# A change to a kernel

A Trainium2 kernel in Tile. Each change is traced through the code before it is run; then its result is given, and at the end why.

## The inputs

From the reference program:

~~~python
kernel_name = 'mk_prb_d1_jaxref_r4_4aa810'
~~~

The reference program's inputs, by name, type and shape:

~~~text
L0_attn_hidden_states: float32 [4, 1024, 512]
L0_attn_Wq: float32 [512, 2048]
L0_attn_bq: float32 [2048]
L0_attn_Wcmp: float32 [512, 1]
L0_attn_bcmp: float32 [1]
L0_attn_Wk: float32 [512, 128]
L0_attn_bk: float32 [128]
L0_attn_Wv: float32 [512, 128]
L0_attn_bv: float32 [128]
L0_attn_Wlk: float32 [512, 2048]
L0_attn_blk: float32 [2048]
L0_attn_Wlv: float32 [512, 2048]
L0_attn_blv: float32 [2048]
L0_attn_qn_w: float32 [128]
L0_attn_kn_w: float32 [128]
L0_attn_Wo: float32 [2048, 512]
L0_attn_bo: float32 [512]
L0_ffn_input2: float32 [512, 512]
L0_ffn_scale: float32 []
L0_ffn_scale1: float32 []
~~~

## The kernel

This version passes the check below.

~~~python
import math
from contextlib import ExitStack
import numpy as np
import concourse.bass as bass
import concourse.tile as tile
from concourse import mybir
from concourse.bass import ds, ts
from concourse.masks import make_identity
from concourse._compat import with_exitstack
F32 = mybir.dt.float32
BF16 = mybir.dt.bfloat16
U32 = mybir.dt.uint32
AF = mybir.ActivationFunctionType
ALU = mybir.AluOpType
AX = mybir.AxisListType
P = 128
D = 128
RATIO = 4
ROPE = 64
HALF = ROPE // 2
BLK = 32
NB = P // BLK
EPS_LN = 1e-5
EPS_RMS = 1e-6
NEG = -1e30
TAKEN = 3e38
TAKEN_FROM = 1e38
FP8_MIN_NORMAL = 2.0**-6
FP8_OVERFLOW = 1.1 * 2.0**119
@with_exitstack
def kernel_body(
    ctx: ExitStack,
    tc: tile.TileContext,
    hidden: bass.AP,
    Wq: bass.AP,
    bq: bass.AP,
    Wcmp: bass.AP,
    bcmp: bass.AP,
    Wk: bass.AP,
    bk: bass.AP,
    Wv: bass.AP,
    bv: bass.AP,
    Wlk: bass.AP,
    blk: bass.AP,
    Wlv: bass.AP,
    blv: bass.AP,
    qn_w: bass.AP,
    kn_w: bass.AP,
    Wo: bass.AP,
    bo: bass.AP,
    input2: bass.AP,
    scale: bass.AP,
    scale1: bass.AP,
    rope: bass.AP,
    rows: bass.AP,
    out: bass.AP,
):
    nc = tc.nc
    B, S, HID = hidden.shape
    NH = Wq.shape[1] // D
    KK = HID // P
    NCH = S // P
    NU = NH // 2
    NE = P // RATIO
    NT = B * NCH
    NN = NT * NU
    assert S // RATIO <= 2 * P and NU == 8 and HID == 512
    const = ctx.enter_context(tc.tile_pool(name="const", bufs=1))
    work = ctx.enter_context(tc.tile_pool(name="work", bufs=2))
    dram = ctx.enter_context(tc.tile_pool(name="dram", bufs=2, space=bass.MemoryType.DRAM))
    psum = ctx.enter_context(tc.tile_pool(name="psum", bufs=2, space=bass.MemoryType.PSUM))
    def blocks(v):
        return v.rearrange("p (b i) -> p b i", i=BLK)
    def scratch(name, shape=(P, 512), dtype=F32):
        return work.tile(list(shape), dtype, tag="scratch", name=name, bufs=2)
    def pp(name):
        return psum.tile([P, 512], F32, tag="pp", name=name, bufs=2)
    ctx.enter_context(tc.manual_schedule())
    x_tiles, angles = {}, {}
    def load_x(t, purpose, extra=False):
        b, c = divmod(t, NCH)
        if extra:
            xt = scratch(f"x_{purpose}_{t}")
        else:
            xt = work.tile([P, HID], F32, tag="x", name=f"x_{purpose}_{t}")
        nc.sync.dma_start(xt, hidden[b, ts(c, P), :])
        x_tiles[purpose, t] = xt
    def load_angles(t):
        c = t % NCH
        cs = work.tile([P, ROPE], F32, tag="cs", name=f"cs_{t}")
        nc.sync.dma_start(cs, rope[ts(c, P), :])
        angles[t] = cs
    def load_entry_angles(half):
        cse = work.tile([P, ROPE], F32, tag="cse", name="cse", bufs=1)
        nc.sync.dma_start(
            cse, rope.rearrange("(n r) f -> n r f", r=RATIO)[ts(half, P), RATIO - 1, :]
        )
        return cse
    wqk_sb = [const.tile([P, KK, 512], F32, name=f"wqk_{u}") for u in range(NU)]
    wlv_sb = [const.tile([P, KK, 256], F32, name=f"wlv_{u}") for u in range(NU)]
    wo_sb = [const.tile([P, 2, HID], F32, name=f"wo_{u}") for u in range(NU)]
    def load_wqk(u, engine):
        for i, w in enumerate((Wq, Wlk)):
            engine.dma_start(
                wqk_sb[u][:, :, ts(i, 256)], w[:, ts(u, 256)].rearrange("(k p) n -> p k n", p=P)
            )
    def load_wlv(u, engine):
        engine.dma_start(wlv_sb[u], Wlv[:, ts(u, 256)].rearrange("(k p) n -> p k n", p=P))
    def load_wo(u, engine):
        engine.dma_start(wo_sb[u], Wo[ts(u, 256), :].rearrange("(h p) n -> p h n", p=P))
    wkv_sb = const.tile([P, KK, 2 * D], F32, name="wkv_sb")
    wcmp_sb = const.tile([P, HID], F32, name="wcmp_sb")
    bias_f = work.tile([P, 1024], F32, tag="probT", name="bias_f", bufs=1)[0:BLK, 0:512]
    bkv_sb = const.tile([P, 2 * D], F32, name="bkv_sb")
    norm_w = const.tile([P, 2, D], F32, name="norm_w")
    bcmp_sb = const.tile([P, 1], F32, name="bcmp_sb")
    scales = const.tile([P, 2], F32, name="scales")
    blv_n = work.tile([P, 2, P], F32, tag="cT", name="blv_n", bufs=1)[0:NH, 0, :]
    load_x(0, "norm")
    nc.vector.memset(bias_f, 0.0)
    nc.scalar.dma_start(bias_f[0:NU, 0:256], bq.rearrange("(u n) -> u n", u=NU))
    nc.scalar.dma_start(bias_f[0:NU, 256:512], blk.rearrange("(u n) -> u n", u=NU))
    load_wqk(0, nc.sync)
    nc.scalar.dma_start(wcmp_sb, Wcmp.rearrange("f o -> (f o)").partition_broadcast(P))
    load_wqk(1, nc.sync)
    nc.scalar.dma_start(norm_w[:, 0, :], qn_w.partition_broadcast(P))
    nc.scalar.dma_start(norm_w[:, 1, :], kn_w.partition_broadcast(P))
    nc.scalar.dma_start(bcmp_sb, bcmp.partition_broadcast(P))
    nc.sync.dma_start(wkv_sb[:, :, 0:D], Wk.rearrange("(k p) n -> p k n", p=P))
    nc.sync.dma_start(wkv_sb[:, :, D : 2 * D], Wv.rearrange("(k p) n -> p k n", p=P))
    load_wqk(2, nc.sync)
    load_angles(0)
    cse_here = load_entry_angles(0)
    nc.sync.dma_start(bkv_sb[:, 0:D], bk.partition_broadcast(P))
    nc.sync.dma_start(bkv_sb[:, D : 2 * D], bv.partition_broadcast(P))
    load_wlv(0, nc.sync)
    load_x(1, "norm")
    load_wlv(1, nc.sync)
    load_wlv(2, nc.sync)
    load_angles(1)
    def late_loads():
        nc.sync.dma_start(blv_n, blv.rearrange("(h d) -> h d", h=NH))
        nc.sync.dma_start(scales[:, 0:1], scale.partition_broadcast(P))
        nc.sync.dma_start(scales[:, 1:2], scale1.partition_broadcast(P))
    bias_b = const.tile([P, 512], BF16, name="bias_b")
    nc.vector.memset(bias_b, 0.0)
    nhalf = const.tile([P, 4], F32, name="nhalf")
    inv0 = const.tile([P, 1], F32, name="inv0")
    nc.vector.memset(nhalf, -0.5)
    ones = const.tile([P, BLK], F32, name="ones")
    nc.vector.memset(ones, 1.0)
    nc.scalar.activation(inv0, nhalf[:, 0:1], AF.Exp)
    ident = const.tile([P, P], F32, name="ident")
    make_identity(nc, ident)
    inv = const.tile([P, 1], F32, name="inv")
    sel = const.tile([P, NU], BF16, name="sel")
    mask_b = const.tile([P, 2 * P + NE], BF16, name="mask_b")
    bo_sb = const.tile([P, HID], F32, name="bo_sb")
    blvT = const.tile([P, NH], F32, name="blvT")
    def small_constants():
        part = work.tile([P, 1024], F32, tag="probB", name="part", bufs=1).bitcast(BF16)
        part = part[0:BLK, 0:512]
        nc.vector.tensor_copy(bias_b[0:BLK, :], bias_f)
        nc.vector.tensor_tensor(bias_f, bias_f, bias_b[0:BLK, :], ALU.subtract)
        nc.vector.tensor_copy(part, bias_f)
        nc.vector.tensor_copy(bias_b[BLK : 2 * BLK, :], part)
        nc.vector.tensor_tensor(bias_f, bias_f, part, ALU.subtract)
        nc.vector.tensor_copy(bias_b[2 * BLK : 3 * BLK, :], bias_f)
        nc.vector.tensor_tensor(
            sel, ident[:, 0:NU], ident[:, BLK : BLK + NU], ALU.add
        )
        nc.vector.tensor_tensor(
            sel, sel, ident[:, 2 * BLK : 2 * BLK + NU], ALU.add
        )
        nc.vector.tensor_scalar(
            norm_w[:, 0, :], norm_w[:, 0, :], 1.0 / math.sqrt(D), None, ALU.mult
        )
    def masks():
        mask_f = scratch("mask_f")
        nc.gpsimd.memset(mask_f[:, 0 : 2 * P + NE], 0.0)
        for cols, step, base, mult in (
            (ds(0, P), 1, 0, -1),
            (ds(P, P), -1, 0, 1),
            (ds(2 * P, NE), -RATIO, 1 - RATIO, 1),
        ):
            n = NE if step == -RATIO else P
            nc.gpsimd.affine_select(
                out=mask_f[:, cols],
                in_=mask_f[:, cols],
                compare_op=ALU.is_ge,
                fill=NEG,
                base=base,
                pattern=[[step, n]],
                channel_multiplier=mult,
            )
        nc.vector.tensor_copy(mask_b, mask_f[:, 0 : 2 * P + NE])
    def late_constants():
        nc.sync.dma_start(bo_sb, bo.partition_broadcast(P))
        nc.vector.tensor_tensor(inv, scales[:, 0:1], scales[:, 1:2], ALU.mult)
        nc.vector.reciprocal(inv, inv)
        bp = pp("blvT_ps")
        nc.tensor.transpose(bp[:, 0:NH], blv_n, ident[:NH, :NH])
        nc.scalar.activation(blvT, bp[:, 0:NH], AF.Copy, scale=0.5)
    first_row = {}
    def load_first_row(u):
        row = work.tile([P, 1024], F32, tag="probB", name=f"first_row_{u}", bufs=1)[:, 0:512]
        for i, w in enumerate((Wq, Wlk)):
            nc.sync.dma_start(row[:, ts(i, 256)], w[0, ts(u, 256)].partition_broadcast(P))
        first_row[u] = row
    def fold_first_row(u):
        w = wqk_sb[u]
        nc.vector.tensor_tensor(
            w, w, first_row.pop(u).unsqueeze(1).to_broadcast([P, KK, 512]), ALU.subtract
        )
        for i, bias in enumerate((bq, blk)):
            nc.sync.dma_start(
                w[0:1, 0, ts(i, 256)], bias[ts(u, 256)].partition_broadcast(1)
            )
    def quantize(dst, src, scalar, tag, m=None):
        v = scratch(f"qv_{tag}") if tag[0] == "x" else src
        if m is None:
            m = scratch(f"qm_{tag}")
        nc.vector.tensor_scalar(v, src, scalar, None, ALU.mult)
        nc.vector.tensor_scalar(
            m.bitcast(U32), v.bitcast(U32), 0x7F800000, None, ALU.bitwise_and
        )
        nc.vector.tensor_scalar(m, m, FP8_MIN_NORMAL, 1.5 * 2.0**20, ALU.max, ALU.mult)
        nc.gpsimd.tensor_tensor(v, v, m, ALU.add)
        yield
        nc.gpsimd.tensor_tensor(v, v, m, ALU.subtract)
        yield
        nc.gpsimd.tensor_scalar(m, v, FP8_OVERFLOW, 0.0, ALU.mult, ALU.mult)
        yield
        nc.gpsimd.tensor_tensor(dst, v, m, ALU.add)
        yield
    w2_sb = const.tile([P, KK, HID], BF16, name="w2_sb")
    w2_raw = [wo_sb[NU // 2 + k][:, 0, :] for k in range(KK)]
    def round_w2():
        for k in range(KK):
            spare = wo_sb[NU // 2 + k][:, 1, :]
            yield from quantize(w2_sb[:, k, :], w2_raw[k], scales[:, 1:2], f"w2_{k}", spare)
    def rstd_of(ss, n, mul, eps, name):
        r = work.tile([P, 4], F32, tag="rstd", name=name, bufs=4)
        r = r[: ss.shape[0], 0:n]
        nc.gpsimd.tensor_scalar(r, ss, mul, eps, ALU.mult, ALU.add)
        nc.gpsimd.tensor_tensor(r, r, nhalf[: ss.shape[0], 0:n], ALU.pow)
        return r
    def square_sum(acc, src, name):
        junk = work.tile([P, D], BF16, tag="junk", name=f"junk_{name}", bufs=1)
        nc.scalar.activation(junk[: src.shape[0]], src, AF.Square, accum_out=acc)
    def rotate(th, cs, nh, a, name, bb=None):
        p = th.shape[0]
        a = a.rearrange("p (h t f) -> p h t f", h=nh, t=2)
        if bb is None:
            bb = work.tile([p, nh * ROPE], F32, tag="ropeb", name=f"rb_{name}", bufs=1)
        bb = bb.rearrange("p (h t f) -> p h t f", h=nh, t=2)
        x12 = th[:, :, 0:ROPE].rearrange("p h (t f) -> p h t f", t=2)
        def wide(v):
            return v.unsqueeze(1).unsqueeze(1).to_broadcast([p, nh, 2, HALF])
        nc.gpsimd.tensor_tensor(bb, x12, wide(cs[:, HALF:ROPE]), ALU.mult)
        yield
        nc.vector.tensor_tensor(a, x12, wide(cs[:, 0:HALF]), ALU.mult)
        yield
        nc.vector.tensor_tensor(x12[:, :, 0, :], a[:, :, 0, :], bb[:, :, 1, :], ALU.subtract)
        nc.vector.tensor_tensor(x12[:, :, 1, :], a[:, :, 1, :], bb[:, :, 0, :], ALU.add)
    GC = P // NE
    entries = {}
    chunks = {}
    tokens = {}
    pooled = {}
    def chunk_prep(t):
        xt = x_tiles.pop(("norm", t))
        st = work.tile([P, 8], F32, tag="lnst", name=f"lnst_{t}")
        nc.vector.bn_stats(st[:, 0:6], xt)
        nc.vector.bn_aggr(st[:, 6:8], st[:, 0:6])
        r = rstd_of(st[:, 7:8], 1, 1.0, EPS_LN, f"lnr_{t}")
        yield "statistics"
        if t:
            off = work.tile([P, 2], F32, tag="off", name=f"off_{t}")
            nc.gpsimd.tensor_scalar(off[:, 0:1], st[:, 6:7], -1.0, None, ALU.mult)
            nc.scalar.activation(
                xt, xt, AF.Identity, bias=off[:, 0:1], scale=1.0, accum_out=off[:, 1:2]
            )
            nc.gpsimd.tensor_scalar(off[:, 1:2], off[:, 1:2], 1.0 / HID, None, ALU.mult)
            mean = off[:, 1:2]
        else:
            mean = st[:, 6:7]
        yield "mean"
        nc.vector.tensor_scalar(xt, xt, mean, r, ALU.subtract, ALU.mult)
        yield "normalized"
        xb = None
        if t:
            xb = scratch(f"xb_{t}")
            nc.vector.transpose(
                xb.rearrange("p (b k j) -> p b k j", b=NB, k=KK),
                xt.rearrange("p (k b i) -> p b k i", b=NB, k=KK),
            )
            tokens[t] = dram.tile(
                [BLK, NB * KK, NB, BLK], F32, tag="xb", name=f"xb_dram_{t}", bufs=GC + 2
            )
            stores.extend(
                (
                    tokens[t].rearrange("i f a j -> a i f j")[a],
                    xb[ds(a * BLK, BLK)].rearrange("i (f j) -> i f j", j=BLK),
                )
                for a in range(NB)
            )
        else:
            turn_tokens_here(xt)
        yield "turned"
        log = work.tile([P, 1], F32, tag="log", name=f"log_{t}", bufs=1)
        row = work.tile([P, 2, BLK], F32, tag="row", name=f"row_{t}", bufs=1)
        red = work.tile([P, BLK // RATIO], F32, tag="red", name=f"red_{t}", bufs=1)
        products = work.tile([P, HID], F32, tag="kv", name=f"products_{t}", bufs=1)
        nc.vector.scalar_tensor_tensor(
            products, xt, 1.0, wcmp_sb, ALU.mult, ALU.mult, accum_out=log
        )
        yield "logits"
        nc.vector.tensor_scalar(row[:, 0, :], ones, log, bcmp_sb, ALU.mult, ALU.add)
        nc.vector.transpose(row[:, 1, :], row[:, 0, :])
        fours = row[:, 1, :].rearrange("p (n r) -> p n r", r=RATIO)
        def wide(v):
            return v.unsqueeze(2).to_broadcast([P, BLK // RATIO, RATIO])
        nc.vector.tensor_reduce(red, fours, AX.X, ALU.max)
        nc.vector.tensor_tensor(fours, fours, wide(red), ALU.subtract)
        nc.scalar.activation(row[:, 1, :], row[:, 1, :], AF.Exp)
        yield "exponentials"
        nc.vector.tensor_reduce(red, fours, AX.X, ALU.add)
        nc.vector.reciprocal(red, red)
        nc.vector.tensor_tensor(fours, fours, wide(red), ALU.mult)
        if not t:
            add_tokens_here(row)
            return
        yield "weights"
        nc.vector.tensor_tensor(
            xt.rearrange("p (f j) -> p f j", j=BLK),
            xb.rearrange("p (f j) -> p f j", j=BLK),
            row[:, 1:2, :].to_broadcast([P, NB * KK, BLK]),
            ALU.mult,
        )
        yield "weighed"
        few = xb[:, 0:P]
        nc.vector.tensor_reduce(
            few.rearrange("p (b e k) -> p b k e", b=NB, k=KK),
            xt.rearrange("p (b k e r) -> p b k e r", b=NB, k=KK, r=RATIO),
            AX.X,
            ALU.add,
        )
        g, i = divmod(t, GC)
        if g not in pooled:
            pooled[g] = dram.tile([GC, P, P], F32, tag="pooled", name=f"pooled_{g}")
        stores.append((pooled[g][i], few))
        yield "added"
    def add_tokens_here(row):
        few = scratch("few_here")
        nc.gpsimd.memset(few, 0.0)
        nc.vector.transpose(row[:, 0, :], row[:, 1, :])
        wp = pp("weights_here")
        nc.tensor.matmul(
            wp[:, 0:P], row[:, 0, 0:1].to_broadcast([P, P]), ident, start=True, stop=True
        )
        weighed = scratch("weighed_here")
        nc.vector.tensor_tensor(
            weighed.rearrange("p (k s) -> p k s", k=KK),
            chunks[0][0],
            wp[:, 0:P].unsqueeze(1).to_broadcast([P, KK, P]),
            ALU.mult,
        )
        nc.vector.tensor_reduce(
            few[:, 0 : NE * KK].rearrange("p (n k) -> p k n", k=KK),
            weighed.rearrange("p (k n r) -> p k n r", r=RATIO, k=KK),
            AX.X,
            ALU.add,
        )
        few_here.append(few)
        few_here.append(dram.tile([P, P], F32, tag="few_here", name="few_dram", bufs=1))
        nc.sync.dma_start(few_here[1], few[:, 0 : NE * KK])
    few_here = []
    stores = []
    def turn_tokens_here(xt):
        xp = pp("xp")
        for k in range(KK):
            nc.tensor.transpose(xp[:, ts(k, P)], xt[:, ts(k, P)], ident)
        xnT = work.tile([P, KK, P], F32, tag="xnT", name="xnT_0")
        nc.scalar.copy(xnT.rearrange("p k s -> p (k s)"), xp)
        chunks[0] = (xnT, None)
    def fetch_tokens(t):
        xnT = work.tile([P, KK, P], F32, tag="xnT", name=f"xnT_{t}")
        turned = tokens[t].rearrange("i (b k) a j -> b i (k a j)", b=NB)
        for b in range(NB):
            nc.sync.dma_start(
                xnT[ds(b * BLK, BLK)].rearrange("i k s -> i (k s)"), turned[b]
            )
        chunks[t] = xnT, xones[t % 2]
    xones = [const.tile([P, P], F32, name=f"xone_{i}") for i in range(2)]
    def fetch_with_ones(t):
        turned = tokens.pop(t).rearrange("i (b k) a j -> b i k (a j)", b=NB)
        for b in range(NB):
            lo = 0 if b else 1
            nc.sync.dma_start(
                xones[t % 2][b * BLK + lo : (b + 1) * BLK], turned[b, lo:, 0, :]
            )
    def chunk_entries(g, n):
        b, half = divmod(g, NCH // GC)
        if b not in entries:
            entries[b] = (
                work.tile([P, 2 * P], F32, tag="ckT", name=f"ckT_{b}"),
                [work.tile([P, D], F32, tag=f"cv_{i}", name=f"cv_{i}_{b}") for i in range(2)],
            )
        ckT, cv = entries[b]
        if n == 1:
            few = few_here[0]
        else:
            few = work.tile([P, HID], F32, tag="kv", name=f"fewT_{g}_{n}", bufs=1)
            if n < GC:
                nc.gpsimd.memset(few, 0.0)
            if not g:
                nc.sync.dma_start(few[:, 0 : NE * KK], few_here[1])
            turned = pooled[g].rearrange("c (a i) (b x) -> b i (c a) x", a=NB, b=NB)
            lo = 0 if g else 1
            for i in range(NB):
                nc.sync.dma_start(
                    few[ds(i * BLK, BLK), lo * P : n * P].rearrange("i (a x) -> i a x", x=BLK),
                    turned[i][:, lo * NB : n * NB],
                )
        few = few.rearrange("p (n k) -> p n k", k=KK)
        cse = cse_here if n == 1 else load_entry_angles(half)
        yield "A4"
        ep = pp(f"ep_{g}_{n}")
        for k in range(KK):
            nc.tensor.matmul(
                ep[:, 0 : 2 * D],
                few[:, :, k],
                wkv_sb[:, k, :],
                start=(k == 0),
                stop=(k == KK - 1),
            )
        yield "A5"
        kv = work.tile([P, HID], F32, tag="kv", name=f"kv_{g}_{n}", bufs=1)
        spare = kv[:, 2 * D :]
        kv = kv[:, 0 : 2 * D].rearrange("p (h d) -> p h d", h=2)
        nc.vector.tensor_tensor(
            kv.rearrange("p h d -> p (h d)"), ep[:, 0 : 2 * D], bkv_sb, ALU.add
        )
        nc.scalar.copy(cv[half], kv[:, 1, :])
        ess = work.tile([P, 1], F32, tag="ess", name=f"ess_{g}_{n}", bufs=1)
        square_sum(ess, kv[:, 0, :], f"e{g}_{n}")
        er = rstd_of(ess, 1, 1.0 / D, EPS_RMS, f"er_{g}_{n}")
        yield "B5"
        ck = kv[:, 0:1, :]
        nc.vector.scalar_tensor_tensor(
            ck[:, 0, :], ck[:, 0, :], er, norm_w[:, 1, :], ALU.mult, ALU.mult
        )
        rotation = rotate(
            ck, cse, 1, spare[:, 0:ROPE], f"e{g}_{n}", spare[:, ROPE : 2 * ROPE]
        )
        next(rotation)
        next(rotation)
        yield "A6"
        for _ in rotation:
            pass
        yield "B6"
        cp = pp(f"cp_{g}_{n}")
        nc.tensor.transpose(cp[:, 0:P], ck[:, 0, :], ident)
        nc.scalar.copy(ckT[:, ts(half, P)], cp[:, 0:P])
        yield "A7"
    def chunk_eight(t):
        yield
        xt, xnT = x_tiles["sum", t], chunks[t][0]
        x8 = work.tile([P, KK * P], BF16, tag="x8", name=f"x8_{t}", bufs=1)
        src = xnT.rearrange("p k s -> p (k s)")
        yield from quantize(x8, src, scales[:, 0:1], f"x_{t}")
        nc.gpsimd.tensor_tensor(xt, xt, bo_sb, ALU.add)
        yield
        x8 = x8.rearrange("p (k s) -> p k s", k=KK)
        fp = pp(f"fp_{t}")
        for k in range(KK):
            nc.tensor.matmul(
                fp, x8[:, k, :], w2_sb[:, k, :], start=(k == 0), stop=(k == KK - 1)
            )
        yield
        nc.vector.scalar_tensor_tensor(xt, fp, inv, xt, ALU.mult, ALU.add)
    units = {}
    def place(n):
        return divmod(n, NU)
    def queries(n):
        t, u = place(n)
        xnT, xone = chunks[t]
        qp = psum.tile([P, 512], F32, tag="qp", name=f"qp_{n}")
        for k in range(KK):
            nc.tensor.matmul(
                qp,
                xnT[:, k, :] if k or not t else xone,
                wqk_sb[u][:, k, :],
                start=(k == 0),
                stop=(t > 0 and k == KK - 1),
            )
        if not t:
            nc.tensor.matmul(
                qp, sel[:, u : u + 1].to_broadcast([P, P]), bias_b, start=False, stop=True
            )
        ss = work.tile([P, 4], F32, tag="ss", name=f"ss_{n}")
        units[n] = {"qp": qp, "ss": ss}
    def squares(n, heads):
        w = units[n]
        for i in heads:
            square_sum(w["ss"][:, i : i + 1], w["qp"][:, ts(i, D)], f"{n}_{i}")
    def spread(n):
        w = units[n]
        w["r"] = rstd_of(w["ss"], 4, 1.0 / D, EPS_RMS, f"r_{n}")
    def normalize(n):
        w = units[n]
        qp, r = w.pop("qp"), w["r"]
        th = work.tile([P, 4, D], F32, tag="th", name=f"th_{n}", bufs=1)
        for i in range(4):
            nc.vector.scalar_tensor_tensor(
                th[:, i, :],
                qp[:, ts(i, D)],
                r[:, i : i + 1],
                norm_w[:, i // 2, :],
                ALU.mult,
                ALU.mult,
            )
        thb = work.tile([P, NB, 2, 2 * BLK], F32, tag="thb", name=f"thb_{n}", bufs=1)
        spare = thb.rearrange("p b t x -> p (b t x)")[:, 0 : 4 * ROPE]
        w["rotation"] = rotate(th, angles[place(n)[0]], 4, spare, f"{n}")
        next(w["rotation"])
        w["th"], w["thb"] = th, thb
    def go_on_rotating(n):
        next(units[n]["rotation"])
    def end_rotation(n):
        for _ in units[n].pop("rotation"):
            pass
    def by_dma(n):
        return NU <= n < NN - 1
    def turn_keys_here(n):
        w = units[n]
        th = w.pop("th")
        w.pop("thb")
        w["tq"] = tq = pp(f"tq_{n}")
        for i in range(4):
            nc.tensor.transpose(tq[:, ts(i, P)], th[:, i, :], ident)
    def keep_keys(n):
        w = units[n]
        tq = w.pop("tq").rearrange("p (t g a i) -> p t g a i", t=2, g=2, a=NB)
        qT, lkT = key_tiles(n)
        nc.scalar.copy(qT.rearrange("p a (i g) -> p g a i", g=2), tq[:, 0])
        nc.scalar.copy(lkT.rearrange("p a (g i) -> p g a i", g=2), tq[:, 1])
    def key_tiles(n):
        w = units[n]
        qT = work.tile([P, NB, 2 * BLK], F32, tag="qT", name=f"qT_{n}", bufs=2)
        lkT = work.tile([P, NB, 2 * BLK], F32, tag="lkT", name=f"lkT_{n}", bufs=NU + 2)
        w["qT"], w["lkT"] = qT.rearrange("p a (i g) -> p (a i) g", g=2), lkT
        return qT, lkT
    def turn_keys(n):
        w = units[n]
        th = w.pop("th").rearrange("p g (b i) -> p b g i", i=BLK)
        thb = w.pop("thb")
        nc.vector.transpose(
            thb[:, :, 0, :].rearrange("p b (i g) -> p b g i", g=2), th[:, :, 0:2, :]
        )
        nc.vector.transpose(
            thb[:, :, 1, :].rearrange("p b (g i) -> p b g i", g=2), th[:, :, 2:4, :]
        )
        turned = dram.tile([NB, NB, BLK, 4 * BLK], F32, tag="qk", name=f"qk_{n}")
        for a in range(NB):
            nc.sync.dma_start(
                turned[a].rearrange("b j x -> j b x"),
                thb[ds(a * BLK, BLK)].rearrange("p b t x -> p b (t x)"),
            )
        w["turned"] = turned
    def fetch_keys(n):
        w = units[n]
        turned = w.pop("turned").rearrange("a b j (t x) -> t (b j) a x", t=2)
        for tile_, of in zip(key_tiles(n), (0, 1)):
            nc.sync.dma_start(tile_, turned[of])
    def values_of(n):
        t, u = place(n)
        xnT = chunks[t][0]
        vp = pp(f"vp_{n}")
        for k in range(KK):
            nc.tensor.matmul(
                vp[:, 0:256],
                xnT[:, k, :],
                wlv_sb[u][:, k, :],
                start=(k == 0),
                stop=(k == KK - 1),
            )
        units[n]["vp"] = vp
    def keep_values(n):
        w = units[n]
        lv = work.tile([P, 2, D], F32, tag="lv", name=f"lv_{n}", bufs=NU + 2)
        nc.scalar.copy(lv.rearrange("p h d -> p (h d)"), w.pop("vp")[:, 0:256])
        w["lv"] = lv
    probs = [work.tile([P, 512], F32, name=f"prob_{h}", bufs=1) for h in range(2)]
    def columns(n):
        t, _ = place(n)
        c = t % NCH
        lo = 0 if c else P
        m = (c + 1) * NE
        return c, m, ds(lo, 2 * P - lo), ds(2 * P, m)
    def scores(n, h):
        t, _ = place(n)
        c, m, loc, spa = columns(n)
        w = units[n]
        qT, lkT = w["qT"], w["lkT"]
        ckT, _ = entries[t // NCH]
        if not h:
            w["sc"] = psum.tile([P, 2, 512], F32, tag="sc", name=f"sc_{n}", bufs=1)
        sc = w["sc"][:, h, :]
        q = qT[:, :, h]
        if c:
            nc.tensor.matmul(
                blocks(sc[:, 0:P]),
                q,
                units[n - NU]["lkT"][:, :, ds(h * BLK, BLK)],
                start=True,
                stop=True,
            )
        nc.tensor.matmul(
            blocks(sc[:, P : 2 * P]), q, lkT[:, :, ds(h * BLK, BLK)], start=True, stop=True
        )
        nc.tensor.matmul(sc[:, spa], q, ckT[:, 0:m], start=True, stop=True)
    def weigh(n):
        c, m, loc, spa = columns(n)
        w = units[n]
        sc = w.pop("sc")
        top = work.tile([P, 2, 8], F32, tag="top", name=f"top_{n}")
        neg = [
            [
                work.tile([P, 1], F32, tag=f"neg_{h}_{part}", name=f"neg_{h}_{part}_{n}")
                for part in range(2)
            ]
            for h in range(2)
        ]
        tot = work.tile([P, 2, 2], F32, tag="tot", name=f"tot_{n}")
        taken = work.tile([P, 2, 2 * P], BF16, tag="taken", name=f"taken_{n}", bufs=1)
        if n % (NU * NCH) == 0:
            for prob in probs:
                nc.gpsimd.memset(prob[:, 2 * P + NE : 4 * P], 0.0)
        for h in range(2):
            nc.vector.tensor_tensor_reduce(
                sc[:, h, loc],
                sc[:, h, loc],
                mask_b[:, loc],
                -1.0,
                TAKEN,
                ALU.add,
                ALU.min,
                neg[h][0],
            )
        last = sc[:, :, ds(2 * P + m - NE, NE)]
        nc.vector.tensor_tensor(
            last,
            last,
            mask_b[:, 2 * P : 2 * P + NE].unsqueeze(1).to_broadcast([P, 2, NE]),
            ALU.add,
        )
        for h in range(2):
            nc.vector.max(top[:, h, :], sc[:, h, spa])
            nc.vector.tensor_scalar(
                neg[h][1], top[:, h, 0:1], -1.0, 1e29, ALU.mult, ALU.min
            )
            nc.vector.match_replace(taken[:, h, 0:m], top[:, h, :], sc[:, h, spa], TAKEN)
        for h in range(2):
            nc.scalar.activation(
                probs[h][:, loc],
                sc[:, h, loc],
                AF.Exp,
                bias=neg[h][0],
                scale=-1.0,
                accum_out=tot[:, h, 0:1],
            )
            nc.scalar.activation(probs[h][:, spa], sc[:, h, spa], AF.Exp, bias=neg[h][1])
        w.update(tot=tot, taken=taken)
    def settle(n):
        c, m, loc, spa = columns(n)
        w = units[n]
        tot, taken = w["tot"], w.pop("taken")
        for h in range(2):
            nc.vector.scalar_tensor_tensor(
                probs[h][:, spa],
                taken[:, h, 0:m],
                TAKEN_FROM,
                probs[h][:, spa],
                ALU.is_ge,
                ALU.mult,
                accum_out=tot[:, h, 1:2],
            )
        nc.vector.tensor_scalar(tot, tot, 1e-9, None, ALU.max)
        nc.vector.reciprocal(tot, tot)
    def divide(n):
        _, _, loc, spa = columns(n)
        tot = units[n].pop("tot")
        for h in range(2):
            for part, cols in enumerate((loc, spa)):
                nc.scalar.mul(probs[h][:, cols], probs[h][:, cols], tot[:, h, part : part + 1])
    def parts_of(n):
        c, m, _, _ = columns(n)
        return range(0 if c else 1, 3 if m <= P else 4)
    def of_heads(tile_, n):
        g = 2 * len(parts_of(n))
        return tile_[:, 0 : NB * g * BLK].rearrange("p (b g i) -> p b g i", g=g, i=BLK)
    def turn(n):
        parts = parts_of(n)
        g = len(parts)
        pb = work.tile([P, 1024], F32, tag="probB", name=f"probB_{n}", bufs=1)
        pb = of_heads(pb, n)
        for h in range(2):
            prob = probs[h]
            nc.vector.transpose(
                pb[:, :, ds(h * g, g), :],
                prob[:, parts[0] * P : (parts[-1] + 1) * P].rearrange(
                    "p (g b i) -> p b g i", b=NB, i=BLK
                ),
            )
        turned = dram.tile([P, 1024], F32, tag="pr", name=f"pr_{n}")
        turned = turned[:, 0 : NB * 2 * g * BLK]
        nc.sync.dma_start(turned, pb.rearrange("p b g i -> p (b g i)"))
        units[n]["pr"] = turned
    def turn_here(n):
        w, parts = units[n], parts_of(n)
        g = len(parts)
        w["tp"] = []
        for h in range(2):
            prob = probs[h]
            if h and g == 2:
                tp = tp[:, g * P :]
            else:
                tp = pp(f"tp_{n}_{h}")
            for i in range(g):
                nc.tensor.transpose(tp[:, ts(i, P)], prob[:, ts(parts[i], P)], ident)
            w["tp"].append(tp[:, 0 : g * P])
    def keep_turned(n):
        w, g = units[n], len(parts_of(n))
        probT = work.tile([P, 1024], F32, tag="probT", name=f"probT_{n}", bufs=1)
        probT = of_heads(probT, n)
        for h, tp in enumerate(w.pop("tp")):
            nc.scalar.copy(
                probT[:, :, ds(h * g, g), :],
                tp.rearrange("p (g a i) -> p a g i", a=NB, i=BLK),
            )
        w["probT"] = probT
    def fetch(n):
        probT = work.tile([P, 1024], F32, tag="probT", name=f"probT_{n}", bufs=1)
        probT = of_heads(probT, n)
        turned = units[n].pop("pr").rearrange("(a j) (b x) -> b j a x", a=NB, b=NB)
        for b in range(NB):
            nc.sync.dma_start(
                probT[ds(b * BLK, BLK)].rearrange("j a g i -> j a (g i)"), turned[b]
            )
        units[n]["probT"] = probT
    def values(n):
        t, _ = place(n)
        _, cv = entries[t // NCH]
        w, parts = units[n], parts_of(n)
        cp = psum.tile([P, 2, P], F32, tag="ctx", name=f"cp_{n}", bufs=1)
        probT = w.pop("probT")
        for h in range(2):
            for i in parts:
                if i < 2:
                    v = (w if i else units[n - NU])["lv"][:, h, :]
                else:
                    v = cv[i - 2]
                nc.tensor.matmul(
                    blocks(cp[:, h, :]),
                    v,
                    probT[:, :, h * len(parts) + i - parts[0], :],
                    start=(i == parts[0]),
                    stop=(i == parts[-1]),
                )
        w["cp"] = cp
    def keep_context(n):
        _, u = place(n)
        w = units[n]
        cT = work.tile([P, 2, P], F32, tag="cT", name=f"cT_{n}", bufs=1)
        cp = w.pop("cp")
        for h in range(2):
            nc.scalar.activation(
                cT[:, h, :],
                cp[:, h, :],
                AF.Identity,
                bias=blvT[:, 2 * u + h : 2 * u + h + 1],
                scale=0.5,
            )
        w["cT"] = cT
    outs = {}
    def to_output(n):
        t, u = place(n)
        b, c = divmod(t, NCH)
        if u == 0:
            outs[t] = psum.tile([P, HID], F32, tag="out", name=f"op_{t}", bufs=1)
        op, cT = outs[t], units[n].pop("cT")
        for h in range(2):
            nc.tensor.matmul(
                op,
                cT[:, h, :],
                wo_sb[u][:, h, :],
                start=(u == 0 and h == 0),
                stop=(u == NU - 1 and h == 1),
            )
        if u == NU - 1:
            xt = x_tiles.pop(("sum", t))
            nc.vector.tensor_tensor(xt, xt, op, ALU.add)
            nc.sync.dma_start(out[b, ts(c, P), :], xt)
    running = []
    def steps():
        for g in list(running):
            if next(g, running) is running:
                running.remove(g)
    def until(g, step):
        if step:
            for at in g:
                if at == step:
                    break
    def for_unit(n, *todo):
        if 0 <= n < NN:
            for f, *more in todo:
                f(n, *more)
    warm = pp("warm")
    for _ in range(12):
        nc.tensor.matmul(warm, bias_b[:, 0:P], bias_b, start=True, stop=True)
    FIRST_HALF = {6: "statistics", 7: "mean", 0: "logits", 1: "exponentials", 2: "weights", 3: "added"}
    SECOND_HALF = {7: "turned", 2: "weighed"}
    FIRST_HALF_MORE = {2: "statistics", 3: "normalized", 4: "weights", 5: "added"}
    SECOND_HALF_MORE = {2: "mean", 3: "logits", 4: "weighed"}
    ready = {-1: [0], 0: [1], 1: [2, 3], 2: [4, 5], 3: [6, 7]}
    ready.update({t: [t + GC] for t in range(GC, NT - GC)})
    made = {0: (0, 2), 1: (0, 3), 2: (0, GC), 3: (1, 3), 4: (1, GC)}
    made.update({t: ((t + 1) // GC, GC) for t in range(2 * GC - 1, NT - 1, GC)})
    first, rounding = chunk_prep(0), round_w2()
    until(first, "turned")
    small_constants()
    masks()
    for xone in xones:
        nc.vector.memset(xone[0:1], 1.0)
    start = chunk_entries(0, 1)
    regular = extra = None
    for s in range(-3, NN + 2):
        t, u = place(s)
        if u == 6 and t + 1 in ready:
            regular = chunk_prep(ready[t + 1][0])
        if u == 3 and 0 <= t < NT:
            load_x(t, "sum")
        if u == 4 and t in made:
            begun = chunk_entries(*made[t])
            next(begun)
        if u == 5 and t in made:
            running.append(begun)
        if u == 5 and 0 <= t < NT:
            running.append(chunk_eight(t))
        if u == 4 and 0 <= t and t + 1 in ready:
            load_x(ready[t + 1][0], "norm")
        for_unit(s, (scores, 0), (scores, 1))
        for_unit(s - 2, (keep_context,))
        if s < NU - 1:
            for_unit(s + 1, (turn_keys_here,), (keep_keys,))
        for_unit(s, (weigh,))
        for_unit(s + 3, (queries,))
        if s < 0:
            if s == -3:
                for _ in first:
                    pass
            if s == -1:
                until(start, "A7")
        for_unit(s + 2, (normalize,))
        for_unit(s, (settle,))
        for_unit(s, (divide,))
        for_unit(s + 2, (go_on_rotating,), (end_rotation,))
        if by_dma(s):
            turn(s)
        if s + 2 >= NU:
            for_unit(s + 2, (turn_keys,))
        steps()
        host = t if u < 4 else t + 1
        if host in ready:
            until(regular, FIRST_HALF.get(u))
        two = len(ready.get(t, ())) == 2
        if two and u == 2:
            extra = chunk_prep(ready[t][1])
        if two:
            until(extra, FIRST_HALF_MORE.get(u))
        for_unit(s + 3, (squares, (0, 1, 2, 3)), (spread,))
        for_unit(s - 2, (to_output,))
        steps()
        if host in ready:
            until(regular, SECOND_HALF.get(u))
        if two:
            until(extra, SECOND_HALF_MORE.get(u))
        for_unit(s + 1, (values_of,))
        if not by_dma(s):
            for_unit(s, (turn_here,))
        for_unit(s - 1, (values,))
        if by_dma(s):
            fetch(s)
        else:
            for_unit(s, (keep_turned,))
        if s + 2 >= NU:
            for_unit(s + 2, (fetch_keys,))
        for to, what in stores:
            nc.sync.dma_start(to, what)
        stores.clear()
        if u == 2 and 0 <= t < NT - 1:
            fetch_tokens(t + 1)
        if u == 3 and 0 <= t < NT - 1:
            fetch_with_ones(t + 1)
        if two and u == 1:
            load_x(ready[t][1], "norm", True)
        for_unit(s + 1, (keep_values,))
        if s == -2:
            until(start, "B5")
        if 0 <= s < NU:
            fold_first_row(s)
        if 0 <= s + 1 < NU:
            load_first_row(s + 1)
        if s < NU:
            if s == -2:
                late_loads()
            if s == -1:
                late_constants()
                for k in range(KK):
                    nc.sync.dma_start(w2_raw[k], input2[ts(k, P), :])
            if 0 <= s < KK:
                for _ in range(4):
                    next(rounding, None)
            if 3 <= s + 6 < NU:
                load_wqk(s + 6, nc.sync)
            if 3 <= s + 4 < NU:
                load_wlv(s + 4, nc.sync)
            if 0 <= s + 1 < NU:
                load_wo(s + 1, nc.sync)
        if u == 6 and 0 <= t and t + 2 < NT:
            load_angles(t + 2)
        units.pop(s - 1 - NU, None)
_INS = [
    "L0_attn_hidden_states", "L0_attn_Wq", "L0_attn_bq", "L0_attn_Wcmp", "L0_attn_bcmp",
    "L0_attn_Wk", "L0_attn_bk", "L0_attn_Wv", "L0_attn_bv", "L0_attn_Wlk", "L0_attn_blk",
    "L0_attn_Wlv", "L0_attn_blv", "L0_attn_qn_w", "L0_attn_kn_w", "L0_attn_Wo", "L0_attn_bo",
    "L0_ffn_input2", "L0_ffn_scale", "L0_ffn_scale1",
]
_OUTS = [((4, 1024, 512), "float32")]
def _constants(seq):
    freq = np.float32(1.0) / np.float32(10000.0) ** (
        np.arange(HALF, dtype=np.float32) * np.float32(2.0 / ROPE)
    )
    ang = np.arange(seq, dtype=np.float32)[:, None] * freq[None, :]
    rope = np.concatenate([np.cos(ang), np.sin(ang)], axis=1).astype(np.float32)
    r = np.arange(P) % 32
    rows = [(r // 3 == s) for s in range(3)] + [(r % 3 == k) for k in range(3)]
    return {"rope": rope, "rows": np.stack(rows, axis=1).astype(np.float32)}
def kernel(**inputs):
    import concourse.bacc as _bacc
    from concourse.bass_utils import run_bass_kernel_spmd as _run
    nc = _bacc.Bacc("TRN2", target_bir_lowering=False, num_devices=1)
    given = {name: np.ascontiguousarray(inputs[name]).reshape(np.shape(inputs[name]) or (1,)) for name in _INS}
    given.update(_constants(given[_INS[0]].shape[1]))
    arrays, args = {}, []
    for name, a in given.items():
        arrays[f"in_{name}_dram"] = a
        args.append(
            nc.dram_tensor(
                f"in_{name}_dram", a.shape, mybir.dt.from_np(a.dtype), kind="ExternalInput"
            ).ap()
        )
    for i, (shape, dtype) in enumerate(_OUTS):
        dt = mybir.dt.from_np(np.dtype(dtype))
        args.append(nc.dram_tensor(f"out_{i}_dram", shape, dt, kind="ExternalOutput").ap())
    with tile.TileContext(nc) as tc:
        kernel_body(tc, *args)
    r = _run(nc, [arrays], core_ids=[0])
    return r.results[0]["out_0_dram"]
~~~

## The check

Each version is built for the chip and then run in the instruction-level simulator with its race detector on. The run must end, and the outputs must be finite and agree with the reference within bounds. A version can fail by a data race, a semaphore race, a deadlock, NaN or inf, wrong values, a read of memory that it has not written, or a refusal by the build. The simulator fills memory that was never written with NaN and refuses most reads of bytes that still belong to an earlier tile. Tile gives a tile its slot at its first write; tiles of one tag take their slots in the order in which the code first writes them, while other ready work may be reordered; a deadlock over slots is found when the kernel is built.

## Change 1, to the kernel above

~~~diff
--- before.py
+++ after.py
@@ -822,8 +822,8 @@
         nc.tensor.matmul(warm, bias_b[:, 0:P], bias_b, start=True, stop=True)
     FIRST_HALF = {6: "statistics", 7: "mean", 0: "logits", 1: "exponentials", 2: "weights", 3: "added"}
     SECOND_HALF = {7: "turned", 2: "weighed"}
-    FIRST_HALF_MORE = {2: "statistics", 3: "normalized", 4: "weights", 5: "added"}
-    SECOND_HALF_MORE = {2: "mean", 3: "logits", 4: "weighed"}
+    FIRST_HALF_MORE = {2: "statistics", 3: "normalized", 4: "logits", 5: "weights", 6: "added"}
+    SECOND_HALF_MORE = {2: "mean", 4: "exponentials", 5: "weighed"}
     ready = {-1: [0], 0: [1], 1: [2, 3], 2: [4, 5], 3: [6, 7]}
     ready.update({t: [t + GC] for t in range(GC, NT - GC)})
     made = {0: (0, 2), 1: (0, 3), 2: (0, GC), 3: (1, 3), 4: (1, GC)}
~~~

### Trace

1. The diff has one hunk with two dictionaries.
 - `FIRST_HALF_MORE`: u=4 goes from "weights" to "logits", u=5 from "added" to "weights", and u=6 gains "added".
 - `SECOND_HALF_MORE`: u=3 loses "logits", u=4 goes from "weighed" to "exponentials", and u=5 gains "weighed".
 - Only the `extra` generator moves, for t=1, 2, 3. Tags touched: `scratch` (2 bufs), `kv`, `row`, `log`, `red` (1 each), DRAM `xb` and `pooled`. No shape or index changes.

2. Do the labels still follow the yields? The yield order is statistics, mean, normalized, turned, logits, exponentials, weights, weighed, added. The new order is u2 statistics, mean; u3 normalized; u4 logits (through turned), exponentials; u5 weights, weighed; u6 added. It is monotone, so no `until` runs a generator to its end by mistake.

3. Are stored chunks still in time? For t=1 the extra is chunk 3. Its turned blocks are stored at the end of u=4 and its `few` at the end of u=6. `fetch_tokens(3)` runs at t=2, u=2. `made[2] = (0, GC)` reads `pooled[0]` at t=2, u=4. Both come later in the code, so these reads close.

4. `row`, `log`, `red`: does another chunk claim them meanwhile? The regular chunk of host t has its last use of them at u=2, "weighed". The next regular chunk reaches "logits" at the next t, u=0. The extra uses them from u=4 to u=5, so there is no overlap.

5. `kv`, one slot. At t=1, u=4, `next(begun)` writes `fewT_0_3` by memset and DMA. `products` used to be written at u=3, before it; now it is written at u=4, after it. It must wait for the `ep` matmuls traced in the first `steps()` of u=5. Does PE get there?
 - `scores` at u=5 needs `sc` released by u=4's `weigh`, traced before `products`.
 - `queries(s+3)` needs the `qp` normalized at u=4, also before `products`.
 - `ep` can take the `pp` slot of u=3's `vp`, already copied.
 - ScalarE is held at the extra's Exp, but nothing named here needs work behind it.
 This costs a stall; no cycle appears.

6. `scratch`, two slots, at t=1 (s=13 is u=5). `load_x(3, "norm", True)` at u=1 puts the extra's `xt` in one. At u=4 `xb = scratch(f"xb_{t}")` takes the other, freed by the regular chunk's store at the end of u=3. Both are occupied on entering u=5.

7. Who else wants `scratch` at u=5? `running.append(chunk_eight(t))` happens at u=5. The first `steps()` reaches its bare `yield`. The second enters `quantize` with tag "x_1", which makes `qv_x_1` and `qm_x_1`. Their first writes are `nc.vector.tensor_scalar(v, src, scalar, None, ALU.mult)` and the bitwise-and into m, both on VectorE.

8. In the old order, what preceded that point? `until(extra, "added")` sat in u=5's first half, before the second `steps()`. Both readers of `xt` had been issued, so v had its slot. m waited only for the `few` store on the sync queue, a different engine from VectorE, traced at the end of u=5. That closed.

9. In the new order, before the second `steps()` of u=5 the extra has reached only "weights". Still to come on VectorE are the "weighed" multiply, which writes `xt` and reads `xb` (u=5 second half), and the "added" `tensor_reduce`, which reads `xt` and writes `few` inside `xb` (u=6 first half). v's first write needs `xt` or `xb` released. Releasing `xt` needs the reduce; releasing `xb` needs the reduce and then the DMA of `few`. Both need VectorE to go past v's write.

10. Can the order be escaped? The body enters `tc.manual_schedule()`, which points to issue order as written, and the Trainium skill describes VectorE's queue as strict FIFO. With written order kept, v waits for the reduce and the reduce sits behind v on the same engine: a cycle. How far the builder may lift ready VectorE work over a blocked first write is not printed.

11. Do t=2 and t=3 differ? Each has two `ready` entries and a `chunk_eight(t)` at u=5, so the same cycle would recur. The regular chunk's `xb` at u=7 follows the last use of v and m (first `steps()` of u=7), so that place stays sound.

12. Weighing: no race or value change was found; the stores and reads keep their order. The one fault is slot exhaustion of `scratch` at t=1, u=5, with the releasing instructions behind the waiting one on VectorE. It does not depend on timing. The forecast is a slot deadlock, found at build, with a small chance that reordering saves it.

Verdict before the run: it deadlocks (chance of passing: 9 in 100).

### Result

The version deadlocked.

~~~text
DeadlockException: Deadlock detected!
Tile qv_x_1_2020 (needed by I-2022, InstTensorScalarPtr from kernel.py::223) is waiting for a slot of tag 'scratch' of pool 'work' (bufs=2); all of that tag's slots are held by x_norm_3_1552, xb_3_1869.
Tile sc_15_2170 (needed by I-2171, InstMatmult from kernel.py::613) is waiting for a slot of tag 'sc' of pool 'psum' (bufs=1); all of that tag's slots are held by sc_14_2050.
If the tiles on a line above must be live at the same time, raise bufs= for their tag or give some of them another tag.
  line 968, in kernel: with tile.TileContext(nc) as tc:
~~~

## Trying a fix

Step 9 found this: qv_x_1_2020 is v, asking `scratch` (bufs=2) while x_norm_3_1552 and xb_3_1869 await the reduce behind it on VectorE. sc_15_2170, waiting on sc_14_2050, likely follows. Weighing and adding must precede u=5's second `steps()`; a third buffer would cost scarce SBUF.

~~~diff
--- before.py
+++ after.py
@@ -823,6 +823,6 @@
     FIRST_HALF = {6: "statistics", 7: "mean", 0: "logits", 1: "exponentials", 2: "weights", 3: "added"}
     SECOND_HALF = {7: "turned", 2: "weighed"}
-    FIRST_HALF_MORE = {2: "statistics", 3: "normalized", 4: "logits", 5: "weights", 6: "added"}
-    SECOND_HALF_MORE = {2: "mean", 4: "exponentials", 5: "weighed"}
+    FIRST_HALF_MORE = {2: "statistics", 3: "normalized", 4: "logits", 5: "added"}
+    SECOND_HALF_MORE = {2: "mean", 4: "exponentials"}
     ready = {-1: [0], 0: [1], 1: [2, 3], 2: [4, 5], 3: [6, 7]}
     ready.update({t: [t + GC] for t in range(GC, NT - GC)})
~~~

Weights, weighed and added now run in u=5's first half, so v follows the last reader of `x_norm_3`, and m waits only for the store of `few` on the sync queue. The later logits and exponentials remain. The reduce into `few` now follows stores traced at the end of u=4, and `products` still waits for the `ep` matmuls; both waits point to work that needs nothing behind them. A hidden cycle at t=2 or 3 is the remaining risk, and a small one. Chance of passing: 90 in 100.

The patched version passed the check.

The run confirms that finishing "added" in u=5's first half removes the deadlock, at the later hosts t=2 and t=3 too; the patched version was not run on a chip. The patch cures the fault. It gives up "added" at u=6 and the split of "weights", "weighed" and "added" over separate halves, and keeps the later logits and exponentials. That `sc_15` was a mere consequence stays an inference. The try weighed a third buffer by its SBUF alone, but by the printed order one more would not have cured the fault: `v` would take it, and the first write of `m`, also on VectorE ahead of the reduce, would wait in its place.

## Why change 1 failed

When all slots of its tag are held, a tile can take one only when an earlier tile's last use is able to finish, and that use must neither stand behind the waiting write in one in-order queue nor wait for work that does. The slot part comes from the message's `bufs=2` with all slots held; the queue part from the code's order under `tc.manual_schedule()` and the Trainium skill's PSUM page, which calls VectorE's queue strict FIFO. Before the change, `5: "added"` in `FIRST_HALF_MORE` kept the reduce ahead of the `v` write.

On a chip. The build stops while the instructions are being ordered, so no program exists and nothing reaches a chip.

The trace in hindsight. Steps 7 and 9 decided it: the `v` write precedes the reduce on VectorE, and the message names exactly those two holders.

Step 8 is false in its words "Both readers of `xt`". `xt` is read by `bn_stats`, the `off` activation, the mean and rstd `tensor_scalar`, the transpose, the `products` multiply and the reduce; "weighed" only writes it. The conclusion holds.

Step 10 left open whether the builder would lift later work over the blocked write; the failing result shows it did not. Step 5's stall on `kv` formed no cycle: the patched version still writes `products` at u=4, after `fewT`, and passes. Step 11's repeats at t=2 and t=3 never showed by themselves, since the build stopped at t=1; the patched version passes those hosts as well.

To carry over. When a change delays the stages of a generator that holds slots of a shared tag in a manually scheduled kernel, list the next first writes of that tag and check that each of them finds a free slot or one whose last use is issued before that write or sits on another engine's queue, and in either case waits for nothing behind the write, as the store of `few` on the sync queue does for `m`.
